# A change to a kernel

A Trainium2 kernel in raw Bass. Each change is traced through the code before it is run; then its result is given, and at the end why.

## The inputs

The reference program's inputs, by name, type and shape:

~~~text
L0_attn_x: float32 [16, 1024, 256]
L0_attn_log_A: float32 [256, 32]
L0_attn_B_w: float32 [32, 256]
L0_attn_B_b: float32 [32]
L0_attn_C_w: float32 [32, 256]
L0_attn_C_b: float32 [32]
L0_attn_D_skip: float32 [256]
L0_attn_dt_w: float32 [256, 256]
L0_attn_dt_b: float32 [256]
L0_ffn_wg: float32 [256, 8]
L0_ffn_w1: float32 [8, 256, 1024]
L0_ffn_b1: float32 [8, 1024]
L0_ffn_w2: float32 [8, 1024, 256]
L0_ffn_b2: float32 [8, 256]
~~~

## The kernel

This version passes the check below. Parts that the changes do not touch are left out, as marked.

~~~python
from contextlib import ExitStack
import concourse.bass as bass
from concourse import mybir
ALU = mybir.AluOpType
ACT = mybir.ActivationFunctionType
AX = mybir.AxisListType.X
F32 = mybir.dt.float32
BF16 = mybir.dt.bfloat16
I32 = mybir.dt.int32
P = 128
EPS = 1e-5
def ssm_moe(nc, x, log_a, bc_wt, bc_b, d_skip, dt_wt, dt_b, wg, w1, b1_t, w2, b2,
            ident_d, upper_d, emin_d, iota_d, tokval_d, rsum_d, out):
    B, S, D = x.shape
    T = B * S
    N = log_a.shape[1] // 2
    R = 4
    RD = P // R
    NJ = N // R
    NQ = D // RD
    E, _, H = w1.shape
    CAP = 2 * T // E
    NT = T // P
    KD = D // P
    HALF = S // 2
    TB = HALF // P
    NG = 8
    HPB = N // NG
    STEPS = B * 2 * HPB
    SPE = STEPS // E
    SPS = 2 * HPB
    JPS = 2
    GPP = NQ // 2
    G = 4
    U = 4
    NGRP = NT // G
    HC = H // P
    SL = 2 * T // STEPS
    SJ = SL // P
    Q = S // NG
    LPE = CAP // P
    BIG = float(1 << 20)
# ... lines 43 to 49 stand in the diff
    def groups(a):
        return a.rearrange("(i j p) d -> i p j d", p=P, j=G)
    with ExitStack() as ctx:
        def sb(name, shape, dt=F32):
            return ctx.enter_context(nc.sbuf_tensor(name, shape, dt))
        def sem(name):
            return ctx.enter_context(nc.semaphore(name))
        bank = ctx.enter_context(nc.psum_tensor("bank", [P, 8, 512], F32))
        ident = sb("ident", [P, P])
# ... lines 59 to 70 left out
        wg_sb = sb("wg_sb", [P, KD, E])
# ... lines 72 to 83 left out
        mv = sb("mv", [P, 2, G, 2])
        rstd = sb("rstd", [P, 2, G])
        eps_c = sb("eps_c", [P, 1])
        b_sb = sb("b_sb", [P, 2, S])
# ... lines 88 to 90 left out
        xt_in = dt[:].rearrange("p a t -> p (a t)").rearrange("p (a j d) -> p a j d", a=U, d=D)
        xn = h[:, 0:GPP].rearrange("p a t -> p (a t)").rearrange("p (a j d) -> p a j d", a=U, d=D)
        logit, pos, oh0, oh1 = (dtx[:, i, :].rearrange("p (i e) -> p i e", e=E) for i in range(4))
# ... lines 94 to 100 left out
        e2 = hc[:, 3, HALF - NT:]
        tmp_i, tmp_i2 = (hc[:, 3, n * NT:(n + 1) * NT].bitcast(I32) for n in range(2))
        OHB = 8
        oh_c = hc[:, 4:8].bitcast(BF16).rearrange("p a t -> p (a t)").rearrange("p (s i c r) -> p s i c r", s=2, c=E * LPE, r=2)
# ... lines 105 to 111 stand in the diff
        map_g = sb("map_g", [P, E * LPE])
        slot_dst = sb("slot_dst", [P, SJ + E * LPE + SJ], I32)
        slot_tok = sb("slot_tok", [P, SJ + E * LPE + 2 * SJ], I32)
        slot_k = sb("slot_k", [P, E * LPE, 2])
# ... lines 116 to 122 stand in the diff
        za = sb("za", [P, KD, Q])
        ze = sb("ze", [P, KD, Q])
        bcv = sb("bcv", [2 * N, Q])
        gidx = sb("gidx", [P, SJ], I32)
# ... lines 127 to 130 left out
        xgt = sb("xgt", [P, KD, SL])
        ht = sb("ht", [P, HC, SL])
        o_sb = sb("o_sb", [P, 2, SJ, D])
        y_ps = bank[:, 0:2, :]
# ... lines 135 to 140 stand in the diff
        bc_ps = bank[0:2 * N, 6, KD * Q:(KD + 1) * Q]
        zl_ps = bank[:, 6, KD * Q:2 * KD * Q].rearrange("p (k t) -> p k t", k=KD)
        turn_ps = bank[:, 6, :].rearrange("p (k s) -> p k s", s=SL)
        waits_passed = sem("waits_passed")
        consts_in = sem("consts_in")
        weights_in = sem("weights_in")
        x_in = [sem(f"x_in{i}") for i in range(U)]
        stats_done = sem("stats_done")
        aggr_done = sem("aggr_done")
        std_done = sem("std_done")
# ... lines 151 to 163 stand in the diff
        pe_route = sem("pe_route")
        gate_in = sem("gate_in")
        gate_out = sem("gate_out")
        oh_ready = sem("oh_ready")
        oh_used = sem("oh_used")
        ohp_done = sem("ohp_done")
        low_ready = sem("low_ready")
        map_cleared = sem("map_cleared")
        map_ready = sem("map_ready")
        gates_ready = sem("gates_ready")
# ... lines 174 to 180 stand in the diff
        dtx_in = [sem(f"dtx_in{i}") for i in range(4)]
        dt_st = sem("dt_st")
        dtx_st = sem("dtx_st")
        b_st = sem("b_st")
# ... lines 185 to 190 left out
        fill_done = sem("fill_done")
        evac_done = sem("evac_done")
        xgt_filled = sem("xgt_filled")
        xgt_done = sem("xgt_done")
        c_ready = sem("c_ready")
        a_ready = sem("a_ready")
        u_ready = sem("u_ready")
        scan_done = sem("scan_done")
        hc_done = sem("hc_done")
        nsum_done = sem("nsum_done")
        gate_mul = sem("gate_mul")
        gate_ready = sem("gate_ready")
        yt_ready = sem("yt_ready")
        yt_turned = sem("yt_turned")
        y_evac = sem("y_evac")
        y_out = sem("y_out")
        prep_filled = sem("prep_filled")
        bcv_done = sem("bcv_done")
        v_done = sem("v_done")
        za_done = sem("za_done")
        ze_done = sem("ze_done")
        l_done = sem("l_done")
# ... lines 213 to 220 stand in the diff
        def settle(eng):
            eng.sem_inc(waits_passed, 1)
        def start_at_one(eng, *sems):
            for s in sems:
                eng.sem_inc(s, 1)
        block = ctx.enter_context(nc.Block())
        @block.sync
        def _(sp):
            start_at_one(sp, *xn_out, b_st, dt_st, dtx_st)
            x_g, xn_g = groups(xf), groups(xn_d[:, 0:D])
# ... lines 231 to 237 stand in the diff
                sp.dma_start(dst[:], src).then_inc(consts_in, 16)
            for dst, src in ((a_neg, log_a), (dtw, dt_wt.rearrange("(k p) e -> p k e", p=P)), (dtb, dt_b),
# ... lines 240 to 265 stand in the diff
            def load_w2(e):
                src = w2[bass.ds(e, 1)].rearrange("a (c p) d -> p (a c) d", p=P)
                sp.dma_start(w2_sb[:], src).then_inc(w2_in, 16)
            def load_bc(dst, sem_in, row, jj):
                first = jj // (2 * NG) % 4 * 2 * N + row + jj % NG * R
                src = bc_d[bass.ds(first, R), :].unsqueeze(0).to_broadcast([RD, R, S])
# ... lines 272 to 283 left out
            def store_bc(p, slot, q):
                sp.dma_start(bc_d[bass.ds(slot * 2 * N, 2 * N), bass.ds(q * Q, Q)], bcv[:]).then_inc(b_st, 16)
            def rows_of(t, par, q):
                return t[bass.ds(par * D, D), bass.ds(q * Q, Q)].rearrange("(k p) t -> p k t", p=P)
            def store_dt(p, par, q):
                sp.wait_ge(dt_done, p + 2)
                settle(sp)
                sp.dma_start(rows_of(dt_d, par, q), dt_n[:]).then_inc(dt_st, 16)
            def store_dtx(p, par, q):
# ... lines 293 to 300 stand in the diff
                             xf[i * rows:(i + 1) * rows].rearrange("(p r) d -> p (r d)", p=P)).then_inc(base_out, 16)
            load_w1(0)
            load_w2(0)
            with sp.Fori(0, NG) as q:
                sp.wait_ge(bcv_done, q + 1)
                settle(sp)
# ... lines 307 to 324 stand in the diff
                if gp == 0:
                    load_b(0, 0)
# ... lines 327 to 332 stand in the diff
                    bo, gh, ng = s // SPS, s // HPB % 2, s % HPB
                    b = e * (SPE // SPS) + bo
                    st = e * SPE + s
                    hf = 2 * b + gh
# ... lines 337 to 351 left out
                    def next_b(j):
                        sp.wait_ge(u_ready, st * NG + 4 * j + 3 + 2)
                        settle(sp)
                        sp.wait_ge(b_st, 16 * NG * (b + (2 if s % SPS == SPS - 1 else 1)) + 1)
                        settle(sp)
                        load_b(j, 2 * st + 2 + j)
                    def next_c(j):
                        sp.wait_ge(c_ready, 4 * st + (1 if j == 1 else 3) + 2)
# ... lines 360 to 372 stand in the diff
                    store_dt(NG + 1 + st, seq1 % 2, q1)
# ... lines 374 to 379 stand in the diff
                        next_dt(0)
                        next_dtx(3)
                    next_b(1)
                    if s == SPE - 1:
                        sp.wait_ge(fill_done, st * FS + FD)
# ... lines 385 to 405 left out
            for i in range(2):
                sp.wait_ge(b_in[i], 16 * (STEPS + 1))
                sp.wait_ge(c_in[i], 16 * (STEPS + 1))
            for gp in range(GPP):
                sp.wait_ge(dt_in[gp], 16 * (2 * B + 1))
                sp.wait_ge(dtx_in[gp], 16 * (2 * B + 1))
# ... lines 412 to 457 stand in the diff
                        src = xnt[:, bass.ds(par, 1), k, bass.ds(q * Q, Q)].rearrange("p a t -> p (a t)")
                        mm = pe.matmul(z_ps[:, g * Q:(g + 1) * Q], dtw[:, k, g * P:(g + 1) * P], src,
                                       start=(k == 0), stop=(k == KD - 1))
                return mm
            def prep_bc(par, q):
                for k in range(KD):
                    src = xnt[:, bass.ds(par, 1), k, bass.ds(q * Q, Q)].rearrange("p a t -> p (a t)")
                    mm = pe.matmul(bc_ps, bcw[:, k, :], src, start=(k == 0), stop=(k == KD - 1))
                return mm
            def prep(p, par, q):
                pe.wait_ge(dt_done, p + 1)
                prep_z(par, q)
                prep_bc(par, q).then_inc(prep_filled, 1)
            def count(k):
                pe.wait_ge(gate_in, k + 1)
                ohf = oh[k].rearrange("p i e -> p (i e)")
                for c in range(2):
# ... lines 475 to 500 stand in the diff
                        mm = turn(turn_ps[:, kk, j * P:(j + 1) * P], xg[:, buf, j, kk * P:(kk + 1) * P], True)
                mm.then_inc(xgt_filled, 1)
            def sum_states(th):
                for c in range(GPP):
                    mm = pe.matmul(y_ps[c * RD:(c + 1) * RD, th, :], rsum[:], hc[:, GPP * th + c, :],
                                   start=False, stop=True, skip_group_check=True, tile_position=(0, c * RD))
                mm.then_inc(nsum_done, 1)
            def turn_y(th):
                for tb in range(TB):
                    mm = turn(y_ps[:, th, tb * P:(tb + 1) * P], y_t[:, th, tb * P:(tb + 1) * P], True)
                mm.then_inc(yt_turned, 1)
            def add_skip(par, gh, th):
# ... lines 513 to 520 stand in the diff
            turn_slots(0)
            with pe.Fori(0, E) as e:
                for st_e in range(SPE):
                    b, s = e * (SPE // SPS) + st_e // SPS, st_e % SPS
                    st = b * SPS + s
                    gh, ng = s // HPB, s % HPB
                    hf = 2 * b + gh
                    def free(f):
                        pe.wait_ge(evac_done, st * FS + f + 1)
                        settle(pe)
                    def moe_up(f):
# ... lines 532 to 535 left out
                        for c in range(2):
                            ch = 2 * f + c
                            for kk in range(KD):
                                mm = pe.matmul(m_ps[:, c, :], w1_sb[:, kk, ch * P:(ch + 1) * P], xgt[:, kk, :],
                                               start=(kk == 0), stop=(kk == KD - 1))
                        mm.then_inc(fill_done, 1)
# ... lines 542 to 548 stand in the diff
                        pe.matmul(m_ps[:, j, :], ones[0:1, :], b2_row[:, bass.ds(e * D, D)],
                                  start=False, stop=True).then_inc(fill_done, 1)
                    def quad(i):
                        pe.wait_ge(hc_done, st * 4 + i + 2)
# ... lines 553 to 563 stand in the diff
                    def skip(th):
                        pe.wait_ge(y_evac, 2 * hf + th + 2)
                        settle(pe)
# ... lines 567 to 572 left out
                        y_turned(0)
                    prepare()
                    moe_up(3)
# ... lines 576 to 581 stand in the diff
                    if ng == 0:
                        y_turned(1)
                    moe_down(0)
# ... lines 585 to 589 left out
            for th in range(2):
                pe.wait_ge(hc_done, STEPS * 4 + th + 2)
                sum_states(th)
                pe.wait_ge(yt_ready, 2 * 2 * B + th + 1)
# ... lines 594 to 636 stand in the diff
                    ins = act.activation(zv[:, g, :], z_ps[:, g * Q:(g + 1) * Q], ACT.Identity, bias=dtb[:, g:g + 1])
                return ins
            def evac_bc(p):
                act.wait_ge(b_st, 16 * p + 1)
                return act.activation(bcv[:], bc_ps, ACT.Identity, bias=bcb[:, 0:1])
            def evac_prep(p):
                act.wait_ge(prep_filled, p + 1)
                evac_z(p).then_inc(v_done, 1)
                evac_bc(p).then_inc(bcv_done, 1)
            def softplus(p):
                act.activation(za[:], zv[:], ACT.Abs).then_inc(za_done, 1)
                act.wait_ge(za_done, p + 1)
                act.activation(ze[:], za[:], ACT.Exp, scale=-1.0).then_inc(ze_done, 1)
            def log_part(p):
                act.wait_ge(ze_done, p + 1)
                act.activation(zl_ps, ze[:], ACT.Ln, bias=1.0).then_inc(l_done, 1)
            def low_part(n, buf):
                act.wait_ge(ohp_done, n + 1)
# ... lines 655 to 675 stand in the diff
                act.wait_ge(xgt_filled, turned)
                act.activation(xgt[:], turn_ps, ACT.Copy).then_inc(xgt_done, 1)
                act.wait_ge(xgt_done, turned)
# ... lines 679 to 681 left out
            def y_up(th, gh, turned):
                act.wait_ge(yt_turned, turned)
                act.activation(y_sb[:, th * TB:(th + 1) * TB, gh * P:(gh + 1) * P],
                               y_ps[:, th, :].rearrange("p (j d) -> p j d", d=P), ACT.Copy).then_inc(y_evac, 1)
            act.wait_ge(gate_out, 2)
# ... lines 687 to 692 stand in the diff
            act.activation(c_ps, c_sb[:, 1, 0:HALF], ACT.Copy).then_inc(c_ready, 1)
            with act.Fori(0, E) as e:
                for st_e in range(SPE):
                    b, s = e * (SPE // SPS) + st_e // SPS, st_e % SPS
                    st = b * SPS + s
                    gh, ng = s // HPB, s % HPB
                    hf = 2 * b + gh
                    p = NG + 2 + st
                    def filled(f):
                        act.wait_ge(fill_done, st * FS + f + 1)
                        settle(act)
                    def up_out(f):
                        filled(f)
                        for c in range(2):
                            ch = 2 * f + c
                            ins = act.activation(ht[:, ch, :], m_ps[:, c, :], ACT.Relu,
                                                 bias=b1_sb[:, bass.ds(e * HC + ch, 1)])
                        ins.then_inc(evac_done, 1)
                    def prep_out():
                        act.wait_ge(prep_filled, p + 1)
# ... lines 713 to 723 stand in the diff
                        if i == 0:
                            act.wait_ge(c_in[1], 16 * (st + 2))
                            act.wait_ge(dt_done, p + 2)
# ... lines 727 to 753 left out
                    for k in range(NG):
# ... lines 755 to 771 left out
                        if k == 2:
                            up_out(2)
                            if ng == 0:
                                if gh == 1:
                                    act.wait_ge(y_out, 16 * 2 * (b + 1))
                                y_up(0, 1 - gh, 2 * hf + 1)
# ... lines 778 to 783 stand in the diff
                            act.wait_ge(v_done, p + 1)
                            softplus(p)
                            c_copy(3)
# ... lines 787 to 797 left out
            act.wait_ge(hc_done, 4 * STEPS + 2)
            act.activation(c_ps, c_sb[:, 1, HALF:S], ACT.Copy).then_inc(c_ready, 1)
            act.wait_ge(y_out, 16 * 2 * B)
            for th in range(2):
                y_down(th, 4 * STEPS + th + 1 + NSUM0)
# ... lines 803 to 811 stand in the diff
                settle(pool)
                pool.tensor_tensor(dtx_n[:], dt_n[:],
                                   xnt[:, bass.ds(par, 1), :, bass.ds(q * Q, Q)].rearrange("p a k t -> p (a k) t"),
                                   ALU.mult).then_inc(prep_done, 1)
# ... lines 816 to 886 left out
            pool.wait_ge(o_scattered, 16 * SJ * (STEPS + 2))
            for th in range(2):
                pool.wait_ge(y_evac, 2 * 2 * B + th + 2)
                add_y(2 * B - 2 + th, th)
            pool.wait_ge(y_out, 16 * (2 * B + 2))
# ... lines 892 to 898 stand in the diff
                ins.then_inc(dve_seq, 1)
                dve.wait_ge(dve_seq, seq[0])
            dve.memset(eps_c[:], EPS)
# ... lines 902 to 905 left out
            def stats(par):
                for j in range(G):
                    ins = dve.bn_stats(bstat[:, j, :], xt_in[:, par, j, :])
                return ins
            def aggr(par):
# ... lines 911 to 947 stand in the diff
            for k in range(2):
                link(dve.tensor_reduce(mx[k], logit, AX, ALU.max))
                link(dve.tensor_tensor(pos, logit, per_i(mx[k]), ALU.is_equal))
# ... lines 951 to 956 left out
                dve.sem_inc(gate_in, 1)
            dve.tensor_tensor(e2, mx[1], mx[0], ALU.subtract).then_inc(gate_in, 1)
            def prep_dt(p):
                dve.wait_ge(l_done, p + 1)
                dve.wait_ge(dt_st, 16 * p + 1)
# ... lines 962 to 967 stand in the diff
                dve.wait_ge(pe_route, k + 1)
                for ee in range(E):
                    init = 0.0 if k == 0 else map_g[:, ee:ee + 1]
                    ins = dve.tensor_tensor_scan(pos[:, :, ee], ones[:, 0:NT], tot[:, :, ee], init, ALU.mult, ALU.add)
# ... lines 972 to 983 left out
                link(dve.tensor_scalar(prt[:, k, :], prt[:, k, :], 1.0 / LPE, None, ALU.mult))
                link(dve.tensor_scalar(idx[k], idx[k], float(E), float(LPE), ALU.add, ALU.mult))
                link(dve.tensor_tensor(col[:, k, :], col[:, k, :], idx[k], ALU.add))
# ... lines 987 to 992 stand in the diff
            link(dve.tensor_tensor(gates[:, :, 0], mx[1], loc[0], ALU.mult))
            link(dve.tensor_tensor(mx[0], mx[1], e2, ALU.mult))
            dve.tensor_tensor(gates[:, :, 1], mx[0], loc[1], ALU.mult).then_inc(gates_ready, 1)
# ... lines 996 to 1004 left out
            with dve.Fori(0, NG) as q:
                for o in range(OHQ):
                    g, buf = q * OHQ + o, o % 2
                    dve.wait_ge(oh_used, g + 1)
                    settle(dve)
                    dve.tensor_tensor(oh_p[:, buf], wide(iota_pair, P), pairs(prt_h, g, P), ALU.is_equal).then_inc(ohp_done, 1)
# ... lines 1011 to 1019 stand in the diff
            link(dve.tensor_tensor(map_f[:], map_f[:], map_low, ALU.add))
            link(dve.tensor_copy(tok, map_f[:]))
            dve.tensor_scalar(tok, tok, T - 1, None, ALU.bitwise_and).then_inc(map_ready, 1)
            dve.wait_ge(map_ready, 1)
# ... lines 1024 to 1029 left out
            def weigh(st, i):
                j, th = (0 if i in (2, 3) else 1), i % 2
                dve.wait_ge(c_ready, 4 * st + i + 2)
                dve.wait_ge(nsum_done, 4 * st + i - 1 + NSUM0)
                dve.wait_ge(scan_done, st * NG + (4 if j == 0 else 0) + SCAN0)
# ... lines 1035 to 1041 stand in the diff
                    dve.wait_ge(a_ready, st * NG + k + 2)
                    if k % GPP == 0:
                        dve.wait_ge(hc_done, 4 * st + (1 if k == 0 else 3))
                    dve.tensor_tensor_scan(h[:, k, :], a_ps[k % 2], u[:, k % UB, :], 0.0,
                                           ALU.mult, ALU.add).then_inc(scan_done, 1)
# ... lines 1047 to 1051 left out
def kernel(**inputs):
# ... lines 1053 to 1057 left out
    D = x.shape[2]
    N = g["L0_attn_log_A"].shape[1]
    E, H = g["L0_ffn_b1"].shape
    T = x.shape[0] * x.shape[1]
# ... lines 1062 to 1092 left out
~~~

## The check

Each version is built for the chip and then run in the instruction-level simulator with its race detector on. The run must end, and the outputs must be finite and agree with the reference within bounds. A version can fail by a data race, a semaphore race, a deadlock, NaN or inf, wrong values, a read of memory that it has not written, or a refusal by the build. The simulator fills memory that was never written with NaN and refuses most reads of bytes that still belong to an earlier tile.

## Change 1, to the kernel above

~~~diff
--- before.py
+++ after.py
@@ -43,7 +43,6 @@
     xf = x.rearrange("b s d -> (b s) d")
     outf = out.rearrange("b s d -> (b s) d")
     xn_d = nc.dram_tensor("xn_rows", [T, D + 2], F32, kind="Internal").ap()
-    xnt_d = nc.dram_tensor("xn_transposed", [KD, P, T], F32, kind="Internal").ap()
     bc_d = nc.dram_tensor("bc_rows", [4 * 2 * N, S], F32, kind="Internal").ap()
     dt_d = nc.dram_tensor("dt_rows", [2 * D, S], F32, kind="Internal").ap()
     dtx_d = nc.dram_tensor("dtx_rows", [2 * D, S], F32, kind="Internal").ap()
@@ -105,7 +104,6 @@
         gates = sb("gates", [P, NT, 2])
         UB = 4
         u = sb("u", [P, UB, S])
-        lt_sb = u[0:E, 0, :].rearrange("p (a t) -> p a t", a=2)
         oh_p, oh_low, oh_high = (u[:, i, :].bitcast(BF16).rearrange("p (s i c r) -> p s i c r", s=2, c=P, r=2)
                                  for i in range(1, 4))
         map_f = sb("map_f", [P, E * LPE])
@@ -116,7 +114,8 @@
         xnt = sb("xnt", [P, 2, KD, S])
         dt_n = sb("dt_n", [P, KD, Q])
         dtx_n = sb("dtx_n", [P, KD, Q])
-        xnt_out = b_sb[:].rearrange("p a (k t) -> p a k t", k=KD)
+        xnt_part = [xnt[:, i // 2, :, i % 2 * G * P:(i % 2 + 1) * G * P] for i in range(U)]
+        xr = sb("xr", [P, 2, D])
         y_t = sb("y_t", [P, 2, HALF])
         y_sb = sb("y_sb", [P, 2 * TB, D])
         zv = sb("zv", [P, KD, Q])
@@ -135,6 +134,7 @@
         a_ps = [bank[:, 2 + 2 * i:4 + 2 * i, :].rearrange("p b c -> p (b c)") for i in range(2)]
         c_ps = bank[:, 6, :]
         m_ps = bank[:, 7, :].rearrange("p (c s) -> p c s", s=SL)
+        x_ps = bank[:, 7, 0:KD * P].rearrange("p (k t) -> p k t", k=KD)
         map_ps = bank[:, 4, :]
         map_low, map_high = map_ps[:, 0:E * LPE], map_ps[:, E * LPE:2 * E * LPE]
         z_ps = bank[:, 6, 0:KD * Q]
@@ -151,13 +151,11 @@
         rstd_done = sem("rstd_done")
         xn_done = sem("xn_done")
         xn_out = [sem(f"xn_out{i}") for i in range(U)]
-        xnt_st = [sem(f"xnt_st{i}") for i in range(2)]
+        xr_in = [sem(f"xr_in{i}") for i in range(2)]
         base_out = sem("base_out")
         sk_used = sem("sk_used")
         turned = sem("turned")
         xnt_done = sem("xnt_done")
-        lt_done = sem("lt_done")
-        lt_copied = sem("lt_copied")
         logits_done = sem("logits_done")
         dve_seq = sem("dve_seq")
         zeroed = sem("zeroed")
@@ -174,7 +172,7 @@
         gates_out = sem("gates_out")
         setup_act = sem("setup_act")
         setup_dve = sem("setup_dve")
-        xnt_in = sem("xnt_in")
+        dtx_free = sem("dtx_free")
         b_in = [sem(f"b_in{i}") for i in range(2)]
         c_in = [sem(f"c_in{i}") for i in range(2)]
         dt_in = [sem(f"dt_in{i}") for i in range(4)]
@@ -213,8 +211,9 @@
         dt_done = sem("dt_done")
         prep_done = sem("prep_done")
         FD = HC // 2
-        FS = FD + SJ
-        TURNED0, XNT0, LT0, LOGITS0, SCAN0, NSUM0 = U, 2, 2, 2, UB, 2
+        XF = FD
+        FS = FD + 1 + SJ
+        TURNED0, XNT0, LOGITS0, SCAN0, NSUM0 = U, 2, U, UB, 2
         NBASE = B
         OHQ = 2 * NT // OHB // NG
         OHP = OHB // 2
@@ -231,7 +230,7 @@
             def load_x(par, grp):
                 sp.dma_start(xt_in[:, par], x_g[bass.ds(grp, 1)].rearrange("a p j d -> (a p) j d")).then_inc(x_in[par], 16)
             for r in range(U):
-                load_x(r, r)
+                load_x(r, U + r)
             for dst, src in ((ident, ident_d), (upper, upper_d), (emin, emin_d), (iota, iota_d),
                              (tokval, tokval_d), (rsum, rsum_d), (dskip, d_skip),
                              (wg_sb, wg.rearrange("(k p) e -> p k e", p=P))):
@@ -240,26 +239,22 @@
                              (bcw, bc_wt.rearrange("(k p) e -> p k e", p=P)), (bcb, bc_b),
                              (b1_sb, b1_t), (b2_row, b2.partition_broadcast(1))):
                 sp.dma_start(dst[:], src).then_inc(weights_in, 16)
-            def rows_out(grp, r):
-                sp.wait_ge(xn_done, grp + 2)
+            def rows_out(pos, grp, r):
+                sp.wait_ge(xn_done, pos + 2)
                 sp.dma_start(xn_g[bass.ds(grp, 1)].rearrange("a p j d -> (a p) j d"),
                              xn[:, r]).then_inc(xn_out[r], 16)
-            with sp.Fori(0, NGRP // U - 1) as ii:
+            with sp.Fori(0, NGRP // U - 2) as ii:
                 for r in range(U):
-                    rows_out(ii * U + r, r)
-                    load_x(r, ii * U + r + U)
+                    rows_out(ii * U + r, ii * U + r + U, r)
+                    load_x(r, ii * U + r + 2 * U)
             for r in range(U):
-                rows_out(NGRP - U + r, r)
-                if r == 0:
-                    load_x(0, 0)
-            for r in range(2):
-                sp.wait_ge(xnt_st[r], 16 * (NGRP // 2) + 1)
+                rows_out(NGRP - 2 * U + r, NGRP - U + r, r)
+                load_x(r, r)
+            for r in range(U):
+                rows_out(NGRP - U + r, r, r)
             for r in range(U):
                 sp.wait_ge(xn_out[r], 16 * (NGRP // U) + 1)
-                sp.wait_ge(x_in[r], 16 * (NGRP // U + (r == 0)))
-            def load_xnt(par, b):
-                src = xnt_d.rearrange("k p t -> p k t")[:, :, bass.ds(b * S, S)]
-                sp.dma_start(xnt[:, par], src).then_inc(xnt_in, 16)
+                sp.wait_ge(x_in[r], 16 * (NGRP // U))
             def load_w1(e):
                 src = w1[bass.ds(e, 1)].rearrange("a (k p) h -> p (a k) h", p=P)
                 sp.dma_start(w1_sb[:], src).then_inc(w1_in, 16)
@@ -293,8 +288,9 @@
                 sp.wait_ge(prep_done, p + 2)
                 settle(sp)
                 sp.dma_start(rows_of(dtx_d, par, q), dtx_n[:]).then_inc(dtx_st, 16)
-            load_xnt(0, 0)
-            load_xnt(1, 1)
+            def load_rows(buf, seq, q):
+                sp.dma_start(xr[:, buf, :], xn_d[bass.ds(seq * S + q * Q, Q), 0:D]).then_inc(xr_in[buf], 16)
+            load_rows(0, 1, 3)
             rows = T // NBASE
             for i in range(NBASE):
                 sp.dma_start(outf[i * rows:(i + 1) * rows].rearrange("(p r) d -> p (r d)", p=P),
@@ -307,18 +303,10 @@
                 store_bc(q, 0, q)
                 store_dt(q, 0, q)
                 store_dtx(q, 0, q)
-            sp.wait_ge(bcv_done, NG + 1)
-            store_bc(NG, 1, 0)
-            store_dt(NG, 1, 0)
-            store_dtx(NG, 1, 0)
-            sp.wait_ge(bcv_done, NG + 2)
-            store_bc(NG + 1, 1, 1)
-            sp.wait_ge(base_out, 16 * NBASE)
-            sp.wait_ge(xnt_in, 32)
-            sp.wait_ge(b_st, 16 * (NG + 2) + 1)
-            sp.wait_ge(dt_st, 16 * (NG + 1) + 1)
-            sp.wait_ge(dtx_st, 16 * (NG + 1) + 1)
-            sp.wait_ge(map_ready, 1)
+            sp.wait_ge(b_st, 16 * NG + 1)
+            sp.wait_ge(dt_st, 16 * NG + 1)
+            sp.wait_ge(dtx_st, 16 * NG + 1)
+            sp.wait_ge(dtx_free, 1)
             for gp in range(GPP):
                 load_dt(0, 0, gp)
                 load_dtx(0, 0, gp)
@@ -327,6 +315,17 @@
                     load_c(1, 1)
             load_b(1, 1)
             load_c(0, 0)
+            sp.wait_ge(bcv_done, NG + 1)
+            store_bc(NG, 1, 0)
+            store_dt(NG, 1, 0)
+            store_dtx(NG, 1, 0)
+            sp.wait_ge(bcv_done, NG + 2)
+            store_bc(NG + 1, 1, 1)
+            sp.wait_ge(base_out, 16 * NBASE)
+            sp.wait_ge(b_st, 16 * (NG + 2) + 1)
+            sp.wait_ge(dt_st, 16 * (NG + 1) + 1)
+            sp.wait_ge(dtx_st, 16 * (NG + 1) + 1)
+            sp.wait_ge(map_ready, 1)
             sp.wait_ge(gates_out, 16)
             with sp.Fori(0, E) as e:
                 for s in range(SPE):
@@ -360,13 +359,6 @@
                         settle(sp)
                         load_c(j, 2 * st + 2 - j)
                     last = ng == HPB - 1
-                    if ng == 1:
-                        sp.wait_ge(sk_used, 2 * (hf + 1))
-                        settle(sp)
-                        sp.wait_ge(xnt_in, 16 * (hf + 2))
-                        settle(sp)
-                        src = xnt_d.rearrange("k p t -> p k t")[:, gh, bass.ds((b + 2) % B * S, S)]
-                        sp.dma_start(xnt[:, bo, gh, :], src).then_inc(xnt_in, 16)
                     next_b(0)
                     if last:
                         next_dtx(0)
@@ -374,6 +366,9 @@
                     if last:
                         next_dtx(1)
                     store_dtx(NG + 1 + st, seq1 % 2, q1)
+                    sp.wait_ge(fill_done, st * FS + 1)
+                    settle(sp)
+                    load_rows((s + 1) % 2, (b + 1 + (s % SPS + 4) // NG) % B, (s % SPS + 4) % NG)
                     next_c(1)
                     if last:
                         next_dtx(2)
@@ -412,46 +407,39 @@
             sp.wait_ge(b_st, 16 * (NG + 2 + STEPS) + 1)
             sp.wait_ge(dt_st, 16 * (NG + 1 + STEPS) + 1)
             sp.wait_ge(dtx_st, 16 * (NG + 1 + STEPS) + 1)
-            sp.wait_ge(xnt_in, 16 * (2 * B + 2))
+            sp.wait_ge(xr_in[0], 16 * (STEPS // 2 + 1))
+            sp.wait_ge(xr_in[1], 16 * (STEPS // 2))
         @block.tensor
         def _(pe):
             def turn(dst, src, start):
                 return pe.matmul(dst, src, ident[:], start=start, stop=True, is_transpose=True, skip_group_check=True)
             pe.sem_inc(turned, TURNED0)
             pe.sem_inc(logits_done, LOGITS0)
-            pe.sem_inc(lt_done, LT0)
             pe.wait_ge(consts_in, 16 * 8)
             lg_ps = bank[:, 4:6, :].rearrange("p b c -> p (b c)")
-            def turn_group(grp, r):
-                pe.wait_ge(xn_done, grp + 2)
-                pe.wait_ge(xnt_done, grp - 1 + XNT0)
+            def turn_group(pos, r):
+                pe.wait_ge(xn_done, pos + 2)
+                pe.wait_ge(xnt_done, pos - 1 + XNT0)
                 for k in range(KD):
                     for j in range(G):
-                        mm = turn(bank[:, 2 * (r % 2) + k, j * P:(j + 1) * P], xn[:, r % U, j, k * P:(k + 1) * P], True)
+                        mm = turn(bank[:, 2 * (r % 2) + k, j * P:(j + 1) * P], xn[:, r, j, k * P:(k + 1) * P], True)
                 mm.then_inc(turned, 1)
-            def logits_group(grp, r):
-                pe.wait_ge(xnt_done, grp + 1 + XNT0)
-                for k in range(KD):
-                    mm = pe.matmul(bank[0:E, 6 + r % 2, :], wg_sb[:, k, :], xnt_out[:, r % 2, k, :],
-                                   start=(k == 0), stop=(k == KD - 1))
-                mm.then_inc(lt_done, 1)
-            def turn_logits(grp, r):
-                pe.wait_ge(lt_copied, grp + 1)
+            def logits_group(pos, r):
+                pe.wait_ge(xnt_done, pos + 1 + XNT0)
                 for j in range(G):
-                    mm = pe.matmul(lg_ps[:, bass.ds((grp * G + j) * E, E)], lt_sb[:, r % 2, j * P:(j + 1) * P],
-                                   ident[0:E, 0:E], start=True, stop=True)
+                    for k in range(KD):
+                        mm = pe.matmul(lg_ps[:, bass.ds((pos * G + j) * E, E)], xnt_part[r][:, k, j * P:(j + 1) * P],
+                                       wg_sb[:, k, :], start=(k == 0), stop=(k == KD - 1))
                 mm.then_inc(logits_done, 1)
             turn_group(0, 0)
             with pe.Fori(0, NGRP // U - 1) as ii:
                 for r in range(U):
+                    turn_group(ii * U + r + 1, (r + 1) % U)
                     logits_group(ii * U + r, r)
-                    turn_group(ii * U + r + 1, r + 1)
-                    turn_logits(ii * U + r, r)
             for r in range(U):
-                logits_group(NGRP - U + r, r)
                 if r < U - 1:
                     turn_group(NGRP - U + r + 1, r + 1)
-                turn_logits(NGRP - U + r, r)
+                logits_group(NGRP - U + r, r)
             def prep_z(par, q):
                 for g in range(KD):
                     for k in range(KD):
@@ -475,26 +463,32 @@
                     pe.matmul(bank[:, c, :], upper[:], ohf[:, c * 512:(c + 1) * 512], start=True, stop=True)
                     mm = pe.matmul(bank[:, 2 + c, :], ones[:], ohf[:, c * 512:(c + 1) * 512], start=True, stop=True)
                 mm.then_inc(pe_route, 1)
+            def map_batch(n, o):
+                pe.wait_ge(oh_ready, n + 1)
+                pe.wait_ge(low_ready, n + 1)
+                for r in range(OHB):
+                    i, k = r // 2, r % 2
+                    pe.matmul(map_low, oh_low[:, o % 2, i, :, k], oh_c[:, o % 2, i, :, k],
+                              start=False, stop=True, skip_group_check=True)
+                    mm = pe.matmul(map_high, oh_high[:, o % 2, i, :, k], oh_c[:, o % 2, i, :, k],
+                                   start=False, stop=True, skip_group_check=True)
+                mm.then_inc(oh_used, 1)
+            pe.wait_ge(weights_in, 16 * 7)
             for k in range(2):
+                prep(k, 0, k)
                 count(k)
                 if k == 0:
                     pe.wait_ge(gate_out, 1)
             pe.wait_ge(map_cleared, 1)
-            pe.wait_ge(weights_in, 16 * 7)
-            pe.wait_ge(xnt_in, 32)
-            with pe.Fori(0, NG) as q:
-                prep(q, 0, q)
+            with pe.Fori(0, NG - 2) as q:
+                prep(q + 2, 0, q + 2)
                 for o in range(OHQ):
                     n = q * OHQ + o
-                    pe.wait_ge(oh_ready, n + 1)
-                    pe.wait_ge(low_ready, n + 1)
-                    for r in range(OHB):
-                        i, k = r // 2, r % 2
-                        pe.matmul(map_low, oh_low[:, o % 2, i, :, k], oh_c[:, o % 2, i, :, k],
-                                  start=False, stop=True, skip_group_check=True)
-                        mm = pe.matmul(map_high, oh_high[:, o % 2, i, :, k], oh_c[:, o % 2, i, :, k],
-                                       start=False, stop=True, skip_group_check=True)
-                    mm.then_inc(oh_used, 1)
+                    map_batch(n, o)
+            for q in (NG - 2, NG - 1):
+                prep(q + 2, 1, q + 2 - NG)
+                for o in range(OHQ):
+                    map_batch(q * OHQ + o, o)
             def turn_slots(buf):
                 for kk in range(KD):
                     for j in range(SJ):
@@ -513,8 +507,6 @@
                 pe.matmul(y_ps[:, th, :], dskip_m[:, gh, :],
                           xnt[:, bass.ds(par, 1), gh, th * HALF:(th + 1) * HALF].rearrange("p a t -> p (a t)"),
                           start=True, stop=True, skip_group_check=True).then_inc(sk_used, 1)
-            for p in (NG, NG + 1):
-                prep(p, 1, p - NG)
             pe.wait_ge(map_ready, 1)
             pe.wait_ge(dt_done, NG + 3)
             pe.wait_ge(xg_in, 16 * SJ)
@@ -542,7 +534,7 @@
                     def moe_down(j):
                         if j == 0:
                             pe.wait_ge(w2_in, 16 * (e + 1))
-                        free(FD + j)
+                        free(FD + 1 + j)
                         for c in range(HC):
                             pe.matmul(m_ps[:, j, :], ht[:, c, j * P:(j + 1) * P], w2_sb[:, c, :],
                                       start=(c == 0), stop=False)
@@ -553,11 +545,16 @@
                         sum_states(i % 2)
                     def prepare():
                         par, q = (b + 1 + (s + 2) // NG) % 2, (s + 2) % NG
-                        pe.wait_ge(xnt_in, 16 * (hf + 2 + ng // 2))
                         pe.wait_ge(hc_done, st * 4 + 3)
                         settle(pe)
                         prep_z(par, q)
                         prep_bc(par, q).then_inc(prep_filled, 1)
+                    def turn_rows():
+                        pe.wait_ge(xr_in[s % 2], 16 * (e * (SPE // 2) + st_e // 2 + 1))
+                        free(XF)
+                        for kk in range(KD):
+                            mm = turn(x_ps[:, kk, :], xr[:, s % 2, kk * P:(kk + 1) * P], True)
+                        mm.then_inc(fill_done, 1)
                     def y_turned(th):
                         pe.wait_ge(yt_ready, 2 * hf + th + 1)
                         turn_y(th)
@@ -576,6 +573,7 @@
                     if ng == 0:
                         skip(0)
                     quad(1)
+                    turn_rows()
                     pe.wait_ge(xg_in, 16 * SJ * (st + 2))
                     pe.wait_ge(hc_done, st * 4 + 4)
                     turn_slots((s + 1) % 2)
@@ -594,43 +592,33 @@
                 turn_y(th)
         @block.scalar
         def _(act):
-            start_at_one(act, *xnt_st, evac_done, a_ready, c_ready, y_evac, gate_ready)
+            start_at_one(act, evac_done, a_ready, c_ready, y_evac, gate_ready)
             act.sem_inc(xnt_done, XNT0)
             act.wait_ge(setup_dve, 1)
             act.wait_ge(aggr_done, 1)
             def std(par):
                 return act.activation(rstd[:, par, :], mv[:, par, :, 1], ACT.Sqrt, bias=eps_c[:, 0:1])
-            xnt_g = xnt_d.rearrange("k p (i t) -> i p k t", t=G * P)
+            def turned_out(pos, r):
+                act.wait_ge(turned, pos + 1 + TURNED0)
+                act.wait_ge(logits_done, pos - U + 1 + LOGITS0)
+                act.activation(xnt_part[r], bank[:, 2 * (r % 2):2 * (r % 2) + 2, :], ACT.Copy).then_inc(xnt_done, 1)
             std(0).then_inc(std_done, 1)
-            with act.Fori(0, NGRP // U) as ii:
+            with act.Fori(0, NGRP // U - 1) as ii:
                 for r in range(U):
-                    grp = ii * U + r
-                    act.wait_ge(aggr_done, grp + 2)
-                    act.wait_ge(xn_done, grp + 1)
+                    act.wait_ge(aggr_done, ii * U + r + 2)
+                    settle(act)
                     std((r + 1) % 2).then_inc(std_done, 1)
-                    act.wait_ge(turned, grp + 1 + TURNED0)
-                    act.wait_ge(xnt_st[r % 2], 16 * (ii * (U // 2) + r // 2) + 1)
-                    act.wait_ge(lt_done, grp - 1 + LT0)
-                    act.activation(xnt_out[:, r % 2].rearrange("p k t -> p (k t)"),
-                                   bank[:, 2 * (r % 2):2 * (r % 2) + 2, :].rearrange("p b c -> p (b c)"),
-                                   ACT.Copy).then_inc(xnt_done, 1)
-                    act.wait_ge(xnt_done, grp + 1 + XNT0)
-                    act.dma_start(xnt_g[bass.ds(grp, 1)].rearrange("a p k t -> (a p) k t"),
-                                  xnt_out[:, r % 2]).then_inc(xnt_st[r % 2], 16)
-                    act.wait_ge(lt_done, grp + 1 + LT0)
-                    act.wait_ge(logits_done, grp - 1 + LOGITS0)
-                    settle(act)
-                    act.activation(lt_sb[:, r % 2, :], bank[0:E, 6 + r % 2, :], ACT.Copy).then_inc(lt_copied, 1)
+                    turned_out(ii * U + r, r)
+            for r in range(U):
+                if r < U - 1:
+                    act.wait_ge(aggr_done, NGRP - U + r + 2)
+                    std((r + 1) % 2).then_inc(std_done, 1)
+                turned_out(NGRP - U + r, r)
             act.preload_act_table_set("natural_log_exp_and_others")
             act.wait_ge(weights_in, 16 * 7)
             act.activation(a_neg[:], a_neg[:], ACT.Exp).then_inc(setup_act, 1)
             act.wait_ge(setup_act, 1)
             act.mul(a_neg[:], a_neg[:], -1.0).then_inc(setup_act, 1)
-            act.wait_ge(gate_in, 3)
-            act.activation(e2, e2, ACT.Exp).then_inc(setup_act, 1)
-            act.wait_ge(setup_act, 3)
-            act.wait_ge(gates_ready, 1)
-            act.dma_start(xn_d[:, D:D + 2].rearrange("(i p) d -> p i d", p=P), gates[:]).then_inc(gates_out, 16)
             def evac_z(p):
                 act.wait_ge(dt_done, p + 1)
                 for g in range(KD):
@@ -655,21 +643,28 @@
                 act.activation(oh_low[:, buf].rearrange("p i c r -> p (i c r)"),
                                oh_p[:, buf].rearrange("p i c r -> p (i c r)"), ACT.Copy,
                                scale=tokval[:, 0:1]).then_inc(low_ready, 1)
+            def first_prep(p):
+                evac_prep(p)
+                act.wait_ge(v_done, p + 1)
+                softplus(p)
+                log_part(p)
+            first_prep(0)
+            act.wait_ge(gate_in, 3)
+            act.activation(e2, e2, ACT.Exp).then_inc(setup_act, 1)
+            act.wait_ge(setup_act, 3)
+            first_prep(1)
+            act.wait_ge(gates_ready, 1)
+            act.dma_start(xn_d[:, D:D + 2].rearrange("(i p) d -> p i d", p=P), gates[:]).then_inc(gates_out, 16)
             with act.Fori(0, NG) as q:
                 for o in range(OHQ):
                     low_part(q * OHQ + o, o % 2)
                     if o == 0:
-                        evac_prep(q)
-                        act.wait_ge(v_done, q + 1)
+                        evac_prep(q + 2)
+                        act.wait_ge(v_done, q + 3)
                     if o == 1:
-                        softplus(q)
+                        softplus(q + 2)
                     if o == 2:
-                        log_part(q)
-            for p in (NG, NG + 1):
-                evac_prep(p)
-                act.wait_ge(v_done, p + 1)
-                softplus(p)
-                log_part(p)
+                        log_part(q + 2)
             def decay(k, col):
                 act.activation(a_ps[k % 2], dt[:, k % GPP, :], ACT.Exp, scale=a_neg[:, col:col + 1]).then_inc(a_ready, 1)
             def slots_in(turned):
@@ -687,6 +682,8 @@
             act.wait_ge(zeroed, 2)
             for k in range(2):
                 act.wait_ge(dt_in[k], 16)
+                if k == 1:
+                    act.wait_ge(map_ready, 1)
                 decay(k, k)
             slots_in(1)
             act.wait_ge(c_in[1], 16)
@@ -713,11 +710,16 @@
                         evac_z(p).then_inc(v_done, 1)
                         evac_bc(p).then_inc(bcv_done, 1)
                         act.wait_ge(bcv_done, p + 1)
+                    def rows_turned():
+                        filled(XF)
+                        par, q = (b + 1 + (s + 3) // NG) % 2, (s + 3) % NG
+                        act.activation(xnt[:, bass.ds(par, 1), :, q * Q:(q + 1) * Q].rearrange("p a k t -> p (a k) t"),
+                                       x_ps, ACT.Copy).then_inc(evac_done, 1)
                     def down_out(j):
                         if j == 0:
                             act.wait_ge(o_scattered, 16 * SJ * (st + 1))
                             act.wait_ge(gate_ready, st + 2)
-                        filled(FD + j)
+                        filled(FD + 1 + j)
                         act.activation(o_sb[:, s % 2, j, :], m_ps[:, j, :], ACT.Copy,
                                        scale=gate[:, j:j + 1]).then_inc(evac_done, 1)
                     def c_copy(i):
@@ -778,6 +780,7 @@
                             lay_gather()
                         if k == 4:
                             up_out(3)
+                            rows_turned()
                             if ng == 0:
                                 y_down(1, 4 * st + 2 + NSUM0)
                             slots_in(st + 2)
@@ -803,9 +806,27 @@
                 y_up(th, 1, 2 * 2 * B + th + 1)
         @block.gpsimd
         def _(pool):
-            start_at_one(pool, u_ready, prep_done)
+            start_at_one(pool, u_ready, prep_done, xn_done)
             pool.memset(o_sb[:], 0.0).then_inc(zeroed, 1)
             pool.memset(y_sb[:], 0.0).then_inc(zeroed, 1)
+            def normalise(pos, ii, r):
+                pool.wait_ge(rstd_done, pos + 1)
+                settle(pool)
+                pool.wait_ge(xn_out[r], 16 * ii + 1)
+                settle(pool)
+                pool.wait_ge(turned, pos - U + 1 + TURNED0)
+                settle(pool)
+                for j in range(G):
+                    ins = pool.tensor_scalar(xn[:, r, j, :], xt_in[:, r, j, :], mv[:, r % 2, j, 0:1],
+                                             rstd[:, r % 2, j:j + 1], ALU.subtract, ALU.mult)
+                ins.then_inc(xn_done, 1)
+            with pool.Fori(0, NGRP // U) as ii:
+                for r in range(U):
+                    normalise(ii * U + r, ii, r)
+            pool.wait_ge(turned, NGRP + TURNED0)
+            for r in range(U):
+                pool.wait_ge(xn_out[r], 16 * (NGRP // U) + 1)
+            pool.memset(h[:, GPP:2 * GPP, :], 0.0).then_inc(zeroed, 1)
             def dtx_part(p, par, q):
                 pool.wait_ge(dt_done, p + 2)
                 pool.wait_ge(dtx_st, 16 * p + 1)
@@ -892,7 +913,7 @@
             pool.wait_ge(xg_in, 16 * SJ * (STEPS + 1))
         @block.vector
         def _(dve):
-            start_at_one(dve, xn_done, hc_done, dt_done)
+            start_at_one(dve, hc_done, dt_done)
             seq = [0]
             def link(ins):
                 seq[0] += 1
@@ -911,37 +932,32 @@
                 for j in range(G):
                     ins = dve.bn_aggr(mv[:, par, j, :], bstat[:, j, :])
                 return ins
-            dve.wait_ge(x_in[0], 16)
-            stats(0).then_inc(stats_done, 1)
-            dve.wait_ge(stats_done, 1)
-            aggr(0).then_inc(aggr_done, 1)
+            def group(pos, ii, r):
+                dve.wait_ge(x_in[r], 16 * (ii + 1))
+                dve.wait_ge(aggr_done, pos)
+                settle(dve)
+                stats(r).then_inc(stats_done, 1)
+                dve.wait_ge(stats_done, pos + 1)
+                settle(dve)
+                dve.wait_ge(xn_done, pos)
+                settle(dve)
+                aggr(r % 2).then_inc(aggr_done, 1)
+                dve.wait_ge(std_done, pos + 1)
+                settle(dve)
+                dve.reciprocal(rstd[:, r % 2, :], rstd[:, r % 2, :]).then_inc(rstd_done, 1)
             with dve.Fori(0, NGRP // U) as ii:
                 for r in range(U):
-                    grp, s2 = ii * U + r, r % 2
-                    dve.wait_ge(x_in[(r + 1) % U], 16 * (ii + 1 + (r + 1) // U))
-                    dve.wait_ge(aggr_done, grp + 1)
-                    stats((r + 1) % U).then_inc(stats_done, 1)
-                    dve.wait_ge(stats_done, grp + 2)
-                    settle(dve)
-                    dve.wait_ge(xn_done, grp + 1)
-                    settle(dve)
-                    aggr(1 - s2).then_inc(aggr_done, 1)
-                    dve.wait_ge(std_done, grp + 1)
-                    dve.reciprocal(rstd[:, s2, :], rstd[:, s2, :]).then_inc(rstd_done, 1)
-                    dve.wait_ge(rstd_done, grp + 1)
-                    dve.wait_ge(xn_out[r], 16 * ii + 1)
-                    dve.wait_ge(turned, grp - U + 1 + TURNED0)
-                    for j in range(G):
-                        ins = dve.tensor_scalar(xn[:, r, j, :], xt_in[:, r, j, :], mv[:, s2, j, 0:1],
-                                                rstd[:, s2, j:j + 1], ALU.subtract, ALU.mult)
-                    ins.then_inc(xn_done, 1)
+                    group(ii * U + r, ii, r)
             dve.wait_ge(logits_done, NGRP + LOGITS0)
             dve.wait_ge(consts_in, 16 * 8)
             for kk in range(KD):
                 dve.tensor_scalar(dskip_m[:, kk, :], ident[:], dskip[:, kk:kk + 1], None, ALU.mult)
             dve.tensor_copy(num_h[:], iota[:])
             dve.tensor_copy(iota_pair[:], iota[:].unsqueeze(2).to_broadcast([P, E * LPE, 2]))
-            link(dve.tensor_copy(logit.rearrange("p i e -> p (i e)"), bank[:, 4:6, :].rearrange("p b c -> p (b c)")))
+            first = U * G * E
+            logit_f, lg_f = logit.rearrange("p i e -> p (i e)"), bank[:, 4:6, :].rearrange("p b c -> p (b c)")
+            dve.tensor_copy(logit_f[:, first:NT * E], lg_f[:, 0:NT * E - first])
+            link(dve.tensor_copy(logit_f[:, 0:first], lg_f[:, NT * E - first:NT * E]))
             dve.memset(map_ps, 0.0).then_inc(map_cleared, 1)
             per_e = lambda t: t.unsqueeze(1).to_broadcast([P, NT, E])
             per_i = lambda t: t.unsqueeze(2).to_broadcast([P, NT, E])
@@ -962,6 +978,7 @@
                 dve.wait_ge(prep_done, p + 1)
                 dve.scalar_tensor_tensor(out=dt_n[:], in0=zv[:], scalar=0.0, in1=zl_ps,
                                          op0=ALU.max, op1=ALU.add).then_inc(dt_done, 1)
+            prep_dt(0)
             tot = bank[:, 2:4, :].rearrange("p b c -> p (b c)").rearrange("p (i e) -> p i e", e=E)
             before = bank[:, 0:2, :].rearrange("p b c -> p (b c)").rearrange("p (i e) -> p i e", e=E)
             for k in range(2):
@@ -987,6 +1004,8 @@
                 link(dve.tensor_scalar(loc[k], loc[k], float(CAP), None, ALU.is_lt))
                 link(dve.tensor_scalar(idx[k], loc[k], -BIG, BIG, ALU.mult, ALU.add))
                 link(dve.tensor_tensor(col[:, k, :], col[:, k, :], idx[k], ALU.add))
+            dve.sem_inc(dtx_free, 1)
+            prep_dt(1)
             dve.wait_ge(setup_act, 3)
             link(dve.tensor_scalar(mx[0], e2, 1.0, None, ALU.add))
             link(dve.reciprocal(mx[1], mx[0]))
@@ -1011,9 +1030,7 @@
                     dve.tensor_tensor(oh_c[:, buf], wide(iota_pair, E * LPE), pairs(col_h, g, E * LPE), ALU.is_equal)
                     dve.wait_ge(ohp_done, g + 1)
                     dve.tensor_tensor(oh_high[:, buf], oh_p[:, buf], pairs(num_h, g, P), ALU.mult).then_inc(oh_ready, 1)
-                prep_dt(q)
-            prep_dt(NG)
-            prep_dt(NG + 1)
+                prep_dt(q + 2)
             dve.wait_ge(oh_used, 2 * NT // OHB + 2)
             dst, tok = slot_dst[:, SJ:SJ + E * LPE], slot_tok[:, SJ:SJ + E * LPE]
             link(dve.tensor_scalar(map_f[:], map_high, float(P), -1.0, ALU.mult, ALU.add))
@@ -1035,7 +1052,8 @@
                 dve.tensor_tensor(hc[:, GPP * th:GPP * (th + 1), :], h[:, GPP * j:GPP * (j + 1), th * HALF:(th + 1) * HALF],
                                   c_ps.unsqueeze(1).to_broadcast([P, GPP, HALF]), ALU.mult).then_inc(hc_done, 1)
             dve.memset(y_ps.rearrange("p b c -> p (b c)"), 0.0).then_inc(nsum_done, NSUM0)
-            dve.memset(h[:, GPP:2 * GPP, :], 0.0).then_inc(scan_done, SCAN0)
+            dve.wait_ge(zeroed, 3)
+            dve.sem_inc(scan_done, SCAN0)
             with dve.Fori(0, STEPS) as st:
                 for k in range(NG):
                     dve.wait_ge(u_ready, st * NG + k + 2)
~~~

### Trace

1. Hunks in order.
- DRAM `xnt_d`, `lt_sb` and the `xnt_out` view of `b_sb` go. `xnt_part` (views of `xnt`), `xr` [P,2,D] and `x_ps` (bank 7) arrive.
- Semaphores: `xnt_st`, `lt_done`, `lt_copied`, `xnt_in` go; `xr_in[2]`, `dtx_free` come. `FS` gains one, `XF = FD`.
- sync: groups load as 4..31, then 0..3; `load_rows` replaces `load_xnt`; the first dt/dtx/b/c loads precede `map_ready`.
- tensor: logits come directly from `xnt_part`; preps 0 and 1 interleave with `count`; `turn_rows` is added.
- scalar: `turned_out`, `first_prep`, `rows_turned`, and a `map_ready` wait before `decay(1)`.
- gpsimd: `normalise` and the memset of upper `h`.
- vector: `group`, a reordered logit copy, earlier `prep_dt`, `dtx_free`.

2. Sizes. `x_ps` takes Q rows as P columns, so Q=128, S=1024. Bank 6 and the two-bank turn give D=256, KD=2. Eight preps per sequence give SPS=8. Two sequences per expert and NT*E=1024 (banks 4:6) give E=8, B=16, NT=128, NGRP=32, STEPS=128, SPE=16, SJ=2. `moe_up(3)` being last gives FD=4, so FS=7. `xr` adds 2 KiB per partition; the total cannot be formed.

3. Load order. Positions 0..3 hold groups 4..7. The loop of six trips writes `rows_out(ii*U+r, ii*U+r+U, r)` and loads group ii*4+r+8, last 31. Then groups 28..31 go out while 0..3 load, then those go out. Each `x_in[r]` gets 1+6+1=8 loads, matching `16 * (NGRP // U)`; each `xn_out[r]` gets 8 stores plus the starting one. The last four positions fill `xnt_part`: r=0,1 sequence 0, r=2,3 sequence 1.

4. Normalisation on gpsimd. `rstd_done` pos+1 implies aggr, std, and the vector engine's `x_in` wait. Slot reuse: `xn_out[r] >= 16*ii+1` covers the store, `turned >= pos+1` (U at start) covers position pos-4. Can `aggr` overwrite `mv` in use? `dve.wait_ge(xn_done, pos)` with a start of 1 means positions to pos-2 are finished, exactly the last user of that parity. `std(pos)` follows `aggr(pos)`, so `rstd` is covered too. Each operand is SBUF fp32, so gpsimd touches no PSUM.

5. Cycle in this pipeline? Scalar does std(pos+1), then turned_out(pos). Tensor does turn(pos+1), then logits(pos). turn(pos+1) needs normalise(pos+1), which needs std(pos+1), placed ahead of turned_out(pos); turned_out(pos) needs only turn(pos) and logits(pos-4). Turn(pos+1) waits `xnt_done >= pos+2`, meaning turned_out(pos-1), the last reader of its banks. The tail's stds are 29, 30, 31, after the loop's 28. No cycle.

6. Logits. Each [128,8] output uses k=0 start and k=1 accumulate without interleaving. A start clears bank bits, not data, by the Trainium skill's page on PSUM, so earlier columns survive. Positions 0..27 fill columns 0..895; `first`=128, so they go to `logit_f[128:1024]` and the last 128 columns to `[0:128]`. Correct. The map memset on bank 4 follows a `link` on the second copy; the skill's PSUM page calls the VectorE queue strict FIFO, and the wait covers the later copy's completion on that ordered pipeline.

7. Early preps. prep(0) needs `dt_done` 1, given at start. prep(1) needs 2: `prep_dt(0)` on vector, fed by `first_prep(0)`, which precedes scalar's `gate_in` wait. `evac_bc(1)` needs `b_st` 17, which sync supplies after `bcv_done` 1. `prep_dt(1)` needs `prep_done` 2 from gpsimd's part 0 and precedes gates. The gpsimd loop calling `dtx_part` is left out; printed lines show no cycle. Preps 2..7 run in the six-trip loop, 8 and 9 in the tail; scalar and vector use q+2 over eight trips, so all ten match, and `pe.wait_ge(dt_done, NG + 3)`=11 is met.

8. Early loads. Does `load_dtx` overwrite `logit`, `pos`, `oh0`, `oh1` in use? `dtx_free` rises after a `link` at the end of the count loop, after `pe_route` 2, so tensor's reads are over. `dt` aliases `xt_in`, finished by `xn_done`. Aliases in lines 94 to 100 are left out.
`u[1..3]` hold one-hots until `oh_used` ends. The initial `scan_done` credit is still issued by vector after `map_ready`; the gpsimd wait on that credit is among left-out lines, but SCAN0=UB is the count of free `u` slots. `decay(0)` writes banks 2:4, whose last reads precede `gates_ready`; `decay(1)` writes bank 4 and now waits `map_ready`.

9. Is the bare `sem_inc(scan_done, SCAN0)` too early? `zeroed` 3 covers the `h` memset, and gpsimd waits all `xn_out` and `turned` before it, so scans into `h[:, 0:4]`, the `xn` bytes, are also ordered. The `y_ps` memset has its own `nsum_done`.

10. Row reload. Step s writes quarter (s+3)%8; step s loads for s+1 quarter (s+4)%8. At s=7 the load is sequence b+2, quarter 3; the next step (b+1, s=0) writes the parity of b+2, quarter 3. Agreement. The initial load is sequence 1, quarter 3, for step 0, after the `xn_out` waits.
`xr_in`: step 0 wants 16 on buffer 0 (initial load), step 1 wants 16 on buffer 1, step 17 wants 16*(8+0+1)=144, nine loads. Finals are 65 and 64, as waited. Slot reuse: `fill_done >= st*7+1` follows turn_rows(st-1) in tensor order.
The gates DMA touches columns D:D+2 of the same rows, disjoint bytes.

11. `xnt` hazards. prepare at step s reads quarter (s+2), written at s-1; tensor passed `free(5)`, hence that `evac_done`, in moe_down. Overwriting sequence b begins at s=5; the printed `skip(0)` stands under ng==0, so step 4. The placement of skip(1) is left out, though the removed wait `sk_used >= 2*(hf+1)` at ng=1 put it near there. MATMULs complete in program order (skill, TensorE page), and `rows_turned` waits the step's XF fill. gpsimd's old reads lie many steps back, behind `prep_done`.

12. Chunk order. Fill: up 0..3, XF=4, down 5,6. Scalar: up_out(3), rows_turned, later down_out at 5,6. Bank 7 is gated by `free(XF)` and `free(5)`. Deadlock? turn_rows follows quad(1), needing `hc_done` st*4+3, which `prepare()` before moe_up(3) already needed; skip(0) needs y_up(0), done at k==2. `xr` was loaded a step before. y_down(1), which now follows, feeds only y_turned(1), after turn_rows. Other `evac_done` users on gpsimd are left out; their formulas cannot be checked.

13. Weighing. No printed line gives a fault. The riskiest new access is `rows_turned` into `xnt`, closed by `filled(XF)` behind tensor order and by `free(FD + 1 + j)` for its readers. Residual doubt sits in unseen aliases and unseen gpsimd waits. The forecast is that the version passes.

Verdict before the run: it passes the check (chance of passing: 77 in 100).

### Result

The version passed the check. It also gave the right result on a Trainium2 chip.

## Why change 1 passed

A near version failed with a data race:

~~~text
PsumBankConflict: PSUM bank conflict (core 0): Activation WRITE(bank) and the earlier PE WRITE(bank) both use PSUM bank 4, partitions 0-31, and nothing orders them: the earlier instruction is PE instruction #1076 and engine Activation is only synchronized with PE instructions through #1060.
Prior Instruction I-2956 :  PE Matmult out=[dt.float32@bank_set+2304:[[4096, 128], [1, 256]]] in=[dt.bfloat16@hc_set+5633:[[8192, 128], [2, 256]], dt.bfloat16@u_set+6913:[[8192, 128], [2, 128]]] start_tensor_calc=False stop_tensor_calc=True tile_size=(128, 128) tile_position=(0, 0)  update:S[oh_used]++1
[cut]
~~~

From that version to this one:

~~~diff
--- before.py
+++ after.py
@@ -683,4 +683,6 @@
             for k in range(2):
                 act.wait_ge(dt_in[k], 16)
+                if k == 1:
+                    act.wait_ge(map_ready, 1)
                 decay(k, k)
             slots_in(1)
~~~

The tightest place is scalar's `decay(1)`, which writes `a_ps[1]`, banks 4 and 5. Bank 4 is also `map_ps`, where `map_batch` accumulates.

In the kernel before the change, sync waited `sp.wait_ge(map_ready, 1)` before it issued `load_dt`, so `act.wait_ge(dt_in[k], 16)` carried that order. The change issues these loads after `dtx_free` and moves sync's `map_ready` wait behind them. `dt_in[1]` then no longer implies that the map is finished.

The added `act.wait_ge(map_ready, 1)` under `if k == 1:` restores the order. Vector raises `map_ready` after waiting `oh_used` for 2*NT//OHB + 2 = 34 and reading `map_high` and `map_low`.

The near version lacks only these two lines. Its message names PE's bank 4 write at element 2304, that is 2048 + 256, the start of `map_high`, with `S[oh_used]++1`. Scalar was ordered only through #1060; #1076 is 16 later, one batch of 2*OHB matmuls. The Activation instruction is not named; likely it is `decay(1)`.

The deciding rule, stated by the message and by the Trainium skill's PSUM page, is that two engines must not use one bank in the same partitions unordered. The passing version also ran correctly on a chip; the near version on a chip: not run.

The trace in hindsight. The forecast was right. Step 8 decided it: "`decay(1)` writes bank 4 and now waits `map_ready`", which is the line the near version lacks. Step 13 ranked `rows_turned` as riskiest instead; its closing lines hold as well.



The message confirms step 2's sizes: 256 columns for `E * LPE` gives 2T/P = 256, so T = 16384 and NT = 128.

Steps 7, 8, 11 and 12 left doubts on unprinted lines: the gpsimd loop calling `dtx_part`, the aliases, the gpsimd wait on `scan_done`, the place of skip(1) and other `evac_done` users. The pass settles these for the simulator run.

To carry over. When a load is issued earlier and a wait moves behind it, check each engine that waits only on that load's semaphore: it may have inherited the moved wait's order for a PSUM bank it shares with another engine.
